# A change to a kernel

A Trainium2 kernel in raw Bass. Each change is traced through the code before it is run; then its result is given, and at the end why.

## The inputs

From the reference program:

~~~python
kernel_name = 'mk_conv_seq_d4_conv_nchw256_r4_f172ab'
~~~

The reference program's inputs, by name, type and shape:

~~~text
x: float32 [8, 64, 16, 16]
L0_conv_Wq: float32 [8, 64]
L0_conv_bq: float32 [8]
L0_conv_Wk: float32 [8, 64]
L0_conv_bk: float32 [8]
L0_conv_Wv: float32 [32, 64]
L0_conv_bv: float32 [32]
L0_conv_Wo: float32 [64, 32]
L0_conv_bo: float32 [64]
L0_conv_gamma: float32 [1]
L1_conv_Wq: float32 [8, 64]
L1_conv_bq: float32 [8]
L1_conv_Wk: float32 [8, 64]
L1_conv_bk: float32 [8]
L1_conv_Wv: float32 [64, 64]
L1_conv_bv: float32 [64]
L2_conv_gamma0: float32 [64]
L2_conv_beta0: float32 [64]
L2_conv_w0: float32 [64, 64, 3, 3]
L2_conv_gamma1: float32 [64]
L2_conv_beta1: float32 [64]
L2_conv_w1: float32 [64, 64, 3, 3]
L3_conv_weight: float32 [4, 4, 16]
L3_conv_bias: float32 [4, 16]
~~~

## The kernel

This version passes the check below. Parts that the changes do not touch are left out, as marked.

~~~python
from contextlib import ExitStack
import concourse.bass as bass
import numpy as np
from concourse import mybir
F32 = mybir.dt.float32
F16 = mybir.dt.float16
BF16 = mybir.dt.bfloat16
U32 = mybir.dt.uint32
ALU = mybir.AluOpType
ACT = mybir.ActivationFunctionType
AX = mybir.AxisListType
P = 128
B, C, H, W = 8, 64, 16, 16
G = 2
PAIRS = B // G
N = H * W
CH = N // P
FREE = PAIRS * N
LAYERS = 2
ITERS = LAYERS * PAIRS
CQ = C // 8
CV = C // 2
PARTS = ((0, 0), (0, 1), (1, 0), (1, 1), (0, 2), (2, 0), (1, 2), (2, 1))
SPLIT = 3
BLOCK = 32
PART_ROWS = (0, 64, 96)
DIRECT = (0, 1)
TAPS = 9
HALF = 512
Q = 4
CJ = C // Q
NTOT = B * N
BN_EPS = 1e-5
M2 = 2
WARM = (4, 6, 2, 4, 1, 13)
LEAD = 5
WARM_START = 6
E_MIN = 3.2e-19
FP16_ROOM = 128.0
(P_BQK0, P_BQK1, P_GAMMA, P_BO, P_BV0, P_BV1, P_BNG0, P_BNB0, P_BNG1, P_BNB1,
 P_BIAS3) = range(11)
P_W3 = 11
P_DIRECT = P_W3 + Q * Q
P_COLS = P_DIRECT + 1
K_ID = 0
K_M2 = K_ID + P
K_FIRST = K_M2 + 1
K_AVG = K_FIRST
K_DIF = K_AVG + P
K_REP = K_DIF + P
K_ONES = K_REP + P
K_MASKJ = K_ONES + P
K_HOT = K_MASKJ + C
K_EXPO = K_HOT + Q
K_EPSN = K_EXPO + Q
K_OWN = K_EPSN + Q * Q
K_COLS = K_OWN + G * P
A_P0, A_V0, A_O0, A_P1, A_V1 = (P * n for n in range(5))
A_COLS = 5 * P
# ... lines 60 to 79 left out
def selectors():
    out = np.zeros((P, 3, P), np.float16)
    out[:, 0] = np.eye(P)
    for g in range(G):
        for n, pair in enumerate(PARTS):
            for o in range(2):
                for ch in range(CQ):
                    row = PART_ROWS[pair[o]] + (o * G + g) * CQ + ch
                    out[row, 1 + o, g * C + n * CQ + ch] = 1.0
    return out
def build(nc, x, attn_w, params, consts, select, conv_w, out):
    with ExitStack() as ctx:
        def sb(name, shape, dt=F32):
            return ctx.enter_context(nc.sbuf_tensor(name, shape, dt))
        def sem(name):
            return ctx.enter_context(nc.semaphore(name))
        xs = [sb(f"x{n}", [P, FREE]) for n in range(LAYERS + 1)]
        aw = sb("aw", [P, A_COLS])
        prm = sb("prm", [P, P_COLS])
        kst = sb("kst", [P, K_COLS])
        half = sb("half", [P, 3, P], F16)
        cw = [sb(f"cw{n}", [P, TAPS, C]) for n in range(2)]
# ... lines 102 to 106 left out
        qk = sb("qk", [P, ITERS, 2, N], BF16)
        vt = sb("vt", [P, 2, CH, P])
        negmax = sb("negmax", [P, 2, G * CH])
        total = sb("total", [P, 2, G * CH])
        lntot = sb("lntot", [P, 2, G * CH])
# ... lines 112 to 115 left out
        stats = [sb(f"stats{n}", [P, 6 * k]) for n, k in ((0, PAIRS), (1, PAIRS))]
        mv = [sb(f"mv{n}", [P, 2]) for n in range(2)]
        npre = sb("npre", [P, 1])
        act_sum = sb("act_sum", [P, 1])
        tap_all = sb("tap_all", [P, C])
        nxm = sb("nxm", [P, 1])
        nscale = sb("nscale", [P, 1])
        rstd = [sb(f"rstd{n}", [P, 1]) for n in range(2)]
        bn_s = [sb(f"bn_s{n}", [P, 1]) for n in range(2)]
        bn_b = [sb(f"bn_b{n}", [P, 1]) for n in range(2)]
        gb_max, gb_room, pow2, ipow2 = (sb(name, [P, 2]) for name in ("gb_max", "gb_room", "pow2", "ipow2"))
        gb = sb("gb", [P, 2, 2])
        sign = [sb(f"sign{n}", [P, TAPS, C]) for n in range(2)]
        taps = [sb(f"taps{n}", [P, TAPS, C], BF16) for n in range(2)]
        wabs = [sb(f"wabs{n}", [P, 1]) for n in range(2)]
        e_floor, einv, eps1 = (sb(name, [P, 1]) for name in ("e_floor", "einv", "eps1"))
        emean = sb("emean", [P, 2])
        zn = [sb(f"zn{n}", [P, 2, N]) for n in range(2)]
        lnvar = [sb(f"lnvar{n}", [P, 1]) for n in range(2)]
        act32 = sb("act32", [P, FREE])
        base = sb("base", [P, N])
        hi = [sb(f"hi{n}", [P, PAIRS, H, W], F16) for n in range(2)]
        lo = [sb(f"lo{n}", [P, PAIRS, H, W], F16) for n in range(2)]
        xc = sb("xc", [P, FREE])
        yc = sb("yc", [P, FREE])
# ... lines 141 to 162 left out
        both = ctx.enter_context(nc.psum_tensor("both", [P, 2, HALF], F32))
        banks = [both[:, n - 2] if n in (2, 3) else
                 ctx.enter_context(nc.psum_tensor(f"bank{n}", [P, HALF], F32)) for n in range(8)]
        GROUPS = 6 * PAIRS
        pb_rep, pb_v, pb_pv = banks[0], banks[1], banks[3]
        pb_s, pb_t = [banks[n] for n in (2, 4, 5)], banks[6:8]
# ... lines 169 to 174 left out
        PIECES = tuple((k, first) for k in (0, 2) for first in (0, P))
# ... lines 176 to 178 left out
        R_COL = 64
# ... lines 180 to 186 left out
        cw_in = [sem(f"cw_in{n}") for n in range(2)]
        wv0_mm, wv0_set, const0_set = sem("wv0_mm"), sem("wv0_set"), sem("const0_set")
        gbo_set = sem("gbo_set")
        proj_mm, part0_out = sem("proj_mm"), sem("part0_out")
        part1_out, part2_out = sem("part1_out"), sem("part2_out")
        rep_mm, qk_out, keys_out = sem("rep_mm"), sem("qk_out"), sem("keys_out")
        v_mm, v_out = sem("v_mm"), sem("v_out")
        s_mm, max_out = sem("s_mm"), sem("max_out")
        total_out, ln_out, shift_out = sem("total_out"), sem("ln_out"), sem("shift_out")
        shift0_out, shift1_out = sem("shift0_out"), sem("shift1_out")
        rows_mm, rows_out = sem("rows_mm"), sem("rows_out")
        shift_set, ones16_set = sem("shift_set"), sem("ones16_set")
        pow2_out = sem("pow2_out")
        t_mm, exp_out = sem("t_mm"), sem("exp_out")
# ... lines 201 to 203 left out
        wabs_out, e_mm = sem("wabs_out"), sem("e_mm")
# ... lines 205 to 232 left out
        block = ctx.enter_context(nc.Block())
        def x_of(i):
            lay, b = divmod(i, PAIRS)
            return xs[lay][:, b * N:(b + 1) * N]
        def wait_x(eng, i):
            if i < PAIRS:
                eng.wait_ge(x_in[i], 16)
            else:
                eng.wait_ge(x_out, i - PAIRS + 1)
        def mixed(i):
            return pb_pv[:, 0:N] if i < ITERS - 1 else pb_rep[:, 0:N]
        def rows_of(i):
            return pb_s[(2 * i + 1) % 3][:, 0:N]
        def lanes(g):
            return slice(g * C, (g + 1) * C)
        def quarter(q):
            return slice(q * N, (q + 1) * N)
        def proj(i):
            return (pb_v if i == 3 else pb_pv)[:, N:2 * N]
        def direct_banks(i):
            return {0: (pb_pv[:, N:2 * N], pb_s[1][:, 0:N]), 1: (banks[7][:, N:2 * N], pb_s[2][:, 0:N])}[i]
        def splits(i):
            return sum(n not in DIRECT for n in range(i))
        def bias_of(i):
            return P_BQK0 if i < PAIRS else P_BQK1
        def tops(t):
            return t.bitcast(BF16)[:, 1::2]
        def shifts_of(i, part):
            return shift[:, i % 2].rearrange("p u (g c) -> p g u c", g=G)[:, :, :, part]
        def shift_tops(i, part):
            view = shift[:, i % 2].bitcast(BF16)
            return view.rearrange("p u (g c) -> p g u c", g=G)[:, :, :, 2 * part + 1]
        def kept(d, size):
            return slice(max(0, -d), size - max(0, d))
        def shifted(d, size):
            return slice(max(0, d), size + min(0, d))
        def result(n, g):
            first = n * N + g * P
            return res[:, first:first + P]
        def img(ap):
            return ap.rearrange("p (r w) -> p r w", r=H)
        @block.sync
        def _(sp):
            sp.dma_start(xs[0][:, quarter(0)], x[:, quarter(0)]).then_inc(x_in[0], 16)
            sp.dma_start(prm[:], params).then_inc(prm_in, 16)
            sp.dma_start(xs[0][:, quarter(1)], x[:, quarter(1)]).then_inc(x_in[1], 16)
            sp.dma_start(xs[0][:, quarter(2)], x[:, quarter(2)]).then_inc(x_in[2], 16)
# ... lines 280 to 283 left out
            for n in range(2):
                sp.dma_start(cw[n][:], conv_w[n].rearrange("p (t c) -> p t c", t=TAPS)).then_inc(cw_in[n], 16)
            sp.dma_start(kst[:, K_FIRST:], consts[:, K_FIRST:]).then_inc(kst_in, 16)
            for n in range(2):
# ... lines 288 to 293 left out
        def _(pool):
            nc.gpsimd.memset(shift[:], 0.0).then_inc(shift_set, 1)
            nc.gpsimd.memset(ones16[:], 1.0).then_inc(ones16_set, 1)
            def parts1(i):
                pool.wait_ge(part0_out, i + 1)
                if splits(i):
                    pool.wait_ge(part1_out, splits(i))
                some = cut[PART_ROWS[1]:P, i]
                nc.gpsimd.tensor_tensor(some, some, tops(some), ALU.subtract).then_inc(part1_out, 1)
            def parts2(i):
                pool.wait_ge(part1_out, splits(i) + 1)
                if splits(i):
                    pool.wait_ge(part2_out, splits(i))
                some = cut[PART_ROWS[2]:P, i]
                nc.gpsimd.tensor_tensor(some, some, tops(some), ALU.subtract).then_inc(part2_out, 1)
            def shifts(i):
                pool.wait_ge(ln_out, i + 1)
                if i == 0:
                    pool.wait_ge(shift_set, 1)
                if i >= 2:
                    pool.wait_ge(rows_mm, i - 1)
                nc.gpsimd.tensor_tensor(shifts_of(i, 0), negmax[:, i % 2].rearrange("p (g u) -> p g u", g=G),
                                        lntot[:, i % 2].rearrange("p (g u) -> p g u", g=G),
                                        ALU.subtract).then_inc(shift0_out, 1)
                pool.wait_ge(shift0_out, i + 1)
                nc.gpsimd.tensor_tensor(shifts_of(i, 1), shifts_of(i, 0), shift_tops(i, 0),
                                        ALU.subtract).then_inc(shift1_out, 1)
                pool.wait_ge(shift1_out, i + 1)
                nc.gpsimd.tensor_tensor(shifts_of(i, 2), shifts_of(i, 1), shift_tops(i, 1),
                                        ALU.subtract).then_inc(shift_out, 1)
            pool.wait_ge(ones16_set, 1)
            parts1(2)
            parts2(2)
            pool.wait_ge(part2_out, 1)
            shifts(0)
            pool.wait_ge(shift_out, 1)
            parts1(3)
            parts2(3)
            pool.wait_ge(part2_out, 2)
            shifts(1)
            pool.wait_ge(shift_out, 2)
            shifts(2)
            pool.wait_ge(shift_out, 3)
            parts1(4)
            parts2(4)
            pool.wait_ge(part2_out, 3)
            shifts(3)
            pool.wait_ge(shift_out, 4)
            parts1(5)
            parts2(5)
            pool.wait_ge(part2_out, 4)
            shifts(4)
            pool.wait_ge(shift_out, 5)
            parts1(6)
            parts2(6)
            pool.wait_ge(part2_out, 5)
            shifts(5)
            pool.wait_ge(shift_out, 6)
            parts1(7)
            parts2(7)
            pool.wait_ge(part2_out, 6)
            pool.wait_ge(prm_in, 16)
            pool.wait_ge(x_out, PAIRS)
            nc.gpsimd.tensor_scalar(base[:], x_of(ITERS - 1), prm[:, P_BV1:P_BV1 + 1], 1.0,
                                    ALU.add, ALU.mult).then_inc(base_out, 1)
            pool.wait_ge(base_out, 1)
            shifts(6)
            pool.wait_ge(shift_out, 7)
            shifts(7)
            pool.wait_ge(shift_out, 8)
            def tap_values(n):
                pool.wait_ge(sign_out, n + 1)
                pool.wait_ge(pow2_out, 1)
                nc.gpsimd.tensor_scalar(taps[n][:], sign[n][:], pow2[:, n:n + 1], 1.0,
                                        ALU.mult, ALU.mult).then_inc(taps_out, 1)
                pool.wait_ge(taps_out, n + 1)
            tap_values(0)
            tap_values(1)
            def epsilon():
                pool.wait_ge(emean_out, 1)
                nc.gpsimd.tensor_scalar(e_floor[:], emean[:, 0:1], E_MIN, 1.0, ALU.max, ALU.mult).then_inc(floor_out, 1)
                pool.wait_ge(floor_out, 1)
# ... lines 376 to 380 left out
                nc.gpsimd.tensor_tensor(stats[1][:, M2:M2 + 1], stats[1][:, M2:M2 + 1], eps1[:],
                                        ALU.add).then_inc(eps1_set, 1)
                nc.gpsimd.tensor_scalar(nscale[:], emean[:, 1:2], -1.0 / N, 1.0, ALU.mult, ALU.mult).then_inc(pivot_set, 1)
                nc.gpsimd.tensor_scalar(nxm[:], mv[0][:, 0:1], -1.0, 1.0, ALU.mult, ALU.mult).then_inc(pivot_set, 1)
                pool.wait_ge(eps1_set, 1)
                pool.wait_ge(pivot_set, 2)
            for n in range(2):
# ... lines 388 to 392 left out
                pool.wait_ge(shift_part, n + 1)
                nc.gpsimd.tensor_tensor(bn_b[n][:], gb[:, n, 1:2], bn_b[n][:], ALU.subtract).then_inc(shift0_set, 1)
                pool.wait_ge(shift0_set, n + 1)
                if n == 0:
                    epsilon()
            pool.wait_ge(pre_out, 1)
            for q in (1, 3):
                nc.gpsimd.tensor_scalar(xc[:, quarter(q)], xs[LAYERS][:, quarter(q)], npre[:], 1.0,
                                        ALU.add, ALU.mult).then_inc(xc_pool, 1)
            pool.wait_ge(xc_pool, 2)
            pivot = tt[:].rearrange("p i r -> p (i r)")[:, ::2 * Q + 1]
            def power(j):
                nc.gpsimd.tensor_tensor(roots[:, j:j + 1], pivot[:, j:j + 1], kst[:, K_EXPO + j:K_EXPO + j + 1],
                                        ALU.pow).then_inc(root_out, 1)
                pool.wait_ge(root_out, 1 if j == 0 else 2)
            pool.wait_ge(a_out, 1)
            power(0)
# ... lines 410 to 414 left out
        def _(act):
# ... lines 416 to 419 left out
            def first_bias():
                nc.scalar.activation(gbo[:], prm[:, P_BO:P_BO + 1], ACT.Identity,
                                     scale=prm[:, P_GAMMA:P_GAMMA + 1]).then_inc(gbo_set, 1)
            def value_weights():
                act.wait_ge(wv0_mm, 1)
                nc.scalar.activation(wv0[:], pb_e[:, 0:P], ACT.Identity,
                                     scale=prm[:, P_GAMMA:P_GAMMA + 1]).then_inc(wv0_set, 1)
            def value_bias():
                act.wait_ge(gbo_set, 1)
                nc.scalar.activation(const0[:], pb_e[:, P:P + 1], ACT.Identity, scale=prm[:, P_GAMMA:P_GAMMA + 1],
                                     bias=gbo[:]).then_inc(const0_set, 1)
            def first_values():
                act.wait_ge(v_mm, 1)
                act.wait_ge(part0_out, PAIRS)
                nc.scalar.activation(vt[:, 0], pb_v[:, 0:CH * P].rearrange("p (t c) -> p t c", t=CH),
                                     ACT.Identity).then_inc(v_out, 1)
            def direct_keys(i):
                act.wait_ge(proj_mm, i + 1)
                nc.scalar.activation(fp_qk[:, DIRECT.index(i), 1], direct_banks(i)[1][lanes(1)], ACT.Identity,
                                     bias=prm[lanes(1), P_DIRECT:P_DIRECT + 1]).then_inc(keys_out, 1)
            def totals(i, g, halves=range(CH)):
                if i >= 2:
                    act.wait_ge(shift_out, i - 1)
                act.wait_ge(max_out, 2 * i + g + 1)
                for t in halves:
                    n = g * CH + t
                    part = pb_s[(2 * i + g) % 3][:, t * N:(t + 1) * N]
                    nc.scalar.activation(part, part, ACT.Exp,
                                         bias=negmax[:, i % 2, n:n + 1],
                                         accum_out=total[:, i % 2, n:n + 1]).then_inc(total_out, 1)
            def logs(i):
                act.wait_ge(total_out, 4 * i + 4)
                nc.scalar.activation(lntot[:, i % 2, :], total[:, i % 2, :], ACT.Ln).then_inc(ln_out, 1)
            def signs(n):
                act.wait_ge(cw_in[n], 16)
                nc.scalar.activation(sign[n][:], cw[n][:], ACT.Sign).then_inc(sign_out, 1)
            def exps(i, images=range(G)):
                if i >= 2:
                    act.wait_ge(pv_mm, i - 1)
                for g in images:
                    act.wait_ge(t_mm, 2 * i + g + 1)
                    nc.scalar.activation(probs[:, i % 2, g], pb_t[g][:].rearrange("p (t n) -> p t n", t=CH),
                                         ACT.Exp).then_inc(exp_out, 1)
            def shift_rows(i):
                act.wait_ge(rows_mm, i + 1)
                if i >= 2:
                    act.wait_ge(t_mm, 2 * (i - 1))
                nc.scalar.activation(shift_t[:, i % 2, :], rows_of(i), ACT.Identity).then_inc(rows_out, 1)
            first_bias()
# ... lines 469 to 477 left out
            logs(1)
            first_values()
            exps(0)
            totals(2, 0)
            totals(2, 1)
            logs(2)
            exps(1)
            totals(3, 0)
            shift_rows(2)
            totals(3, 1)
            logs(3)
            exps(2)
            shift_rows(3)
            totals(4, 0)
            totals(4, 1)
            logs(4)
            exps(3)
            shift_rows(4)
            totals(5, 0)
            totals(5, 1)
            logs(5)
            exps(4)
            totals(6, 0)
            totals(6, 1)
            logs(6)
            exps(5)
            totals(7, 0)
            totals(7, 1)
            logs(7)
            exps(6)
            exps(7)
            signs(0)
            signs(1)
            act.wait_ge(last_stats, 1)
            nc.scalar.activation(xs[LAYERS][:, quarter(PAIRS - 1)], mixed(ITERS - 1), ACT.Identity).then_inc(x_last, 1)
            act.wait_ge(x_last, 1)
            for n in range(2):
                if n == 1:
                    act.wait_ge(tap_mm, 1)
                    nc.scalar.activation(tap_all[:], pb_taps, ACT.Identity).then_inc(tap_sum_out, 1)
                act.wait_ge(var_out, n + 1)
                nc.scalar.activation(lnvar[n][:], mv[n][:, 1:2], ACT.Ln).then_inc(lnvar_out, 1)
                act.wait_ge(lnvar_out, n + 1)
                nc.scalar.activation(rstd[n][:], lnvar[n][:], ACT.Exp, scale=-0.5).then_inc(rstd_out, 1)
                act.wait_ge(rstd_out, n + 1)
                for q in range(2):
                    act.wait_ge(z_out, 2 * n + q + 1)
                    out_hi = hi[n][:, q].rearrange("p r w -> p (r w)")
                    if n == 1 and q == 1:
                        nc.scalar.activation(out_hi, zn[n][:, q], ACT.Relu, scale=rstd[n][:], bias=gb[:, n, 1:2],
                                             accum_out=act_sum[:]).then_inc(hi_act, 1)
                    else:
                        nc.scalar.activation(out_hi, zn[n][:, q], ACT.Relu, scale=rstd[n][:],
                                             bias=gb[:, n, 1:2]).then_inc(hi_act, 1)
                act.wait_ge(shift0_set, n + 1)
                for q in range(2, PAIRS):
# ... lines 534 to 536 left out
                    nc.scalar.activation(act32[:, quarter(q)], src, ACT.Relu, scale=bn_s[n][:],
                                         bias=bn_b[n][:]).then_inc(act_out, 1)
                if n == 0:
                    act.wait_ge(e_mm, 1)
# ... lines 541 to 543 left out
            nc.scalar.activation(npre[:], pb_pivot, ACT.Identity, scale=nscale[:],
                                 bias=nxm[:]).then_inc(pre_out, 1)
            act.wait_ge(pre_out, 1)
            for q in range(0, PAIRS, 2):
                nc.scalar.activation(xc[:, quarter(q)], xs[LAYERS][:, quarter(q)], ACT.Identity,
                                     bias=npre[:]).then_inc(xc_out, 1)
            for q in range(PAIRS - 1):
                act.wait_ge(yt_mm, q + 1)
# ... lines 552 to 557 left out
            for q in range(2):
                nc.scalar.activation(zc[:, quarter(q)], yc[:, quarter(q)], ACT.Identity,
                                     bias=dmean[:]).then_inc(zc_out, 1)
            act.wait_ge(pivot_out, 1)
            nc.scalar.activation(lnp1[:], tt[:, 1, 1:2], ACT.Ln).then_inc(lnp1_out, 1)
# ... lines 563 to 572 left out
            for q in range(2, PAIRS):
                nc.scalar.activation(zc[:, quarter(q)], yc[:, quarter(q)], ACT.Identity,
                                     bias=dmean[:]).then_inc(zc_out, 1)
            for n in range(len(PIECES)):
                act.wait_ge(fin_mm, 2 * n + 1)
                nc.scalar.activation(result(n, 0), pb_out[n][0][:, 0:P], ACT.Identity,
                                     bias=prm[:, P_BIAS3:P_BIAS3 + 1]).then_inc(res_act, 1)
        @block.tensor
        def _(pe):
            mm = nc.tensor.matmul
            ident = kst[:, K_ID:K_ID + P]
            def value_weights():
                pe.wait_ge(vo0_in, 16)
                pe.wait_ge(prm_in, 16)
                mm(pb_e[:, 0:P], aw[0:C, A_V0:A_V0 + P], aw[0:C, A_O0:A_O0 + P], start=True, stop=True)
                mm(pb_e[:, P:P + 1], aw[0:C, A_O0:A_O0 + P], prm[0:C, P_BV0:P_BV0 + 1],
                   start=True, stop=True).then_inc(wv0_mm, 1)
            one = nc.const_aps.tensor(1.0, (P, 1), BF16)
            filler, filled = one.to_broadcast([P, P]), one.to_broadcast([P, HALF])
            def keep_warm(count, bank=pb_warm):
                for _ in range(count):
                    for h in range(2):
                        mm(bank[lanes(h)], filler[:, lanes(h)], filled, start=True, stop=True)
            def project(i):
                wait_x(pe, i)
                if i in (0, PAIRS):
                    pe.wait_ge(p0_in if i == 0 else aw1_in, 16)
                if i >= 2:
                    pe.wait_ge(part0_out, i - 1 if i < PAIRS else i)
                w = A_P0 if i < PAIRS else A_P1
                if i in DIRECT:
                    for r in range(P // BLOCK):
                        first = w + r * CQ
                        to = slice(r * BLOCK, (r + 1) * BLOCK)
                        last = mm(direct_banks(i)[r // G][to], aw[:, first:first + BLOCK], x_of(i), start=True, stop=True)
                else:
                    for h in range(2):
                        last = mm(proj(i)[lanes(h)], aw[:, w + h * C:w + (h + 1) * C], x_of(i), start=True, stop=True)
                last.then_inc(proj_mm, 1)
            def replicate(i):
                pe.wait_ge(part2_out, splits(i) + 1)
                if splits(i):
                    pe.wait_ge(qk_out, splits(i))
                else:
                    pe.wait_ge(half_in, 16)
                for o in range(2):
                    for h in range(2):
                        last = mm(pb_rep[lanes(h), o * N:(o + 1) * N], half[:, 1 + o, lanes(h)], tops(cut[:, i]),
                                  start=True, stop=True)
                last.then_inc(rep_mm, 1)
            def values(i):
                wait_x(pe, i)
                if i >= 1:
                    pe.wait_ge(v_out, i)
                if i == 0:
                    pe.wait_ge(wv0_set, 1)
                wv = wv0[:] if i < PAIRS else aw[:, A_V1:A_V1 + P]
                for t in range(CH):
                    for h in range(2):
                        cols = t * P + h * C
                        last = mm(pb_v[lanes(h), t * P:(t + 1) * P], x_of(i)[:, cols:cols + C], wv,
                                  start=True, stop=True)
                last.then_inc(v_mm, 1)
            def direct_scores(i, images):
                pe.wait_ge(part0_out, i + 1)
                pe.wait_ge(keys_out, DIRECT.index(i) + 1)
                for g in images:
                    if 2 * i + g >= 3:
                        pe.wait_ge(total_out, CH * (2 * i + g - 2))
                q, k = (fp_qk[:, DIRECT.index(i), o] for o in range(2))
                for t in range(CH):
                    for g in images:
                        rows = slice(BLOCK * g, BLOCK * g + CQ)
                        last = mm(pb_s[(2 * i + g) % 3][:, t * N:(t + 1) * N], q[rows, t * P:(t + 1) * P], k[rows],
                                  start=True, stop=True)
                        if t == CH - 1:
                            last.then_inc(s_mm, 1)
            def scores(i):
                pe.wait_ge(qk_out, splits(i) + 1)
                if i >= 2:
                    pe.wait_ge(rows_out, i - 1)
                for g in range(G):
                    unit = 2 * i + g
                    if unit >= 3:
                        pe.wait_ge(total_out, CH * (unit - 2))
                for t in range(CH):
                    for g in range(G):
                        rows = slice(C * g, C * (g + 1))
                        last = mm(pb_s[(2 * i + g) % 3][:, t * N:(t + 1) * N], qk[rows, i, 0, t * P:(t + 1) * P],
                                  qk[rows, i, 1, :], start=True, stop=True)
                        if t == CH - 1:
                            last.then_inc(s_mm, 1)
            def scores_t(i):
                if i == 0:
                    pe.wait_ge(part0_out, 2)
                    pe.wait_ge(ones16_set, 1)
                    pe.wait_ge(const0_set, 1)
                else:
                    pe.wait_ge(exp_out, 2 * i)
                for t in range(CH):
                    for g in range(G):
                        if i in DIRECT:
                            q, k = (fp_qk[BLOCK * g:BLOCK * g + CQ, DIRECT.index(i), o] for o in range(2))
                            mm(pb_t[g][:, t * N:(t + 1) * N], k[:, t * P:(t + 1) * P], q, start=(t == 0), stop=False,
                               skip_group_check=True)
                            continue
                        rows = slice(C * g, C * (g + 1))
                        mm(pb_t[g][:, t * N:(t + 1) * N], qk[rows, i, 1, t * P:(t + 1) * P],
                           qk[rows, i, 0, :], start=(t == 0), stop=False, skip_group_check=True)
            def add_shifts(i):
                pe.wait_ge(rows_out, i + 1)
                for g in range(G):
                    rows = slice(C * g, C * (g + 1))
                    mm(pb_t[g][:].rearrange("p (t n) -> p t n", t=CH), ones16[rows, :],
                       shift_t[rows, i % 2, :].unsqueeze(1).to_broadcast([C, CH, N]),
                       start=False, stop=True, skip_group_check=True).then_inc(t_mm, 1)
            def shifts_to_rows(i):
                pe.wait_ge(shift_out, i + 1)
                tops = shift[:, i % 2].bitcast(BF16)
                for u in range(CH):
                    for h in range(2):
                        last = mm(rows_of(i)[lanes(h), u * P:(u + 1) * P], tops[:, u, P * h + 1:P * (h + 1):2],
                                  half[:, 0, :], start=True, stop=True)
                last.then_inc(rows_mm, 1)
            def last_shortcut():
                pe.wait_ge(base_out, 1)
                pe.wait_ge(id_in, 16)
                pe.wait_ge(qk_out, splits(ITERS))
                for h in range(2):
                    mm(mixed(ITERS - 1)[lanes(h)], ident[:, lanes(h)], base[:], start=True, stop=False,
                       skip_group_check=True)
            def mix(i):
                pe.wait_ge(v_out, i + 1)
                if i < ITERS - 1:
                    pe.wait_ge(part0_out, min(max(i + 4, PAIRS), ITERS))
                    if i >= 1:
                        pe.wait_ge(x_out, i)
                for g in range(G):
                    pe.wait_ge(exp_out, 2 * i + g + 1)
                    for t in range(CH):
                        last = mm(mixed(i)[g * C:(g + 1) * C], vt[:, i % 2, t, g * C:(g + 1) * C],
                                  probs[:, i % 2, g, t, :], start=(t == 0 and i < ITERS - 1), stop=(t == CH - 1),
                                  skip_group_check=(i == ITERS - 1))
                last.then_inc(pv_mm, 1)
# ... lines 717 to 735 left out
            scores_t(1)
            scores(3)
            add_shifts(1)
            project(4)
            values(2)
            shifts_to_rows(2)
            mix(1)
            scores_t(2)
            add_shifts(2)
            replicate(4)
            project(5)
            scores(4)
            values(3)
            shifts_to_rows(3)
            scores_t(3)
            mix(2)
            replicate(5)
            add_shifts(3)
            project(6)
            scores(5)
            shifts_to_rows(4)
            scores_t(4)
            mix(3)
            replicate(6)
            add_shifts(4)
            project(7)
            scores(6)
            values(4)
            shifts_to_rows(5)
            scores_t(5)
            replicate(7)
            add_shifts(5)
            values(5)
            scores(7)
            mix(4)
            shifts_to_rows(6)
            scores_t(6)
            last_shortcut()
            values(6)
            add_shifts(6)
            mix(5)
            values(7)
            shifts_to_rows(7)
            scores_t(7)
            add_shifts(7)
            mix(6)
            mix(7)
            def combine(n, some):
                cols = slice(some.start * 6, some.stop * 6)
                for other in range(2):
                    for g in range(G):
                        h = 1 - g if other else g
                        own = K_OWN + g * P + h * C
                        last = mm(both[lanes(h), 1 - other, cols], kst[lanes(g), own:own + C],
                                  stats[n][lanes(g), cols], start=True, stop=True)
                if some.stop == PAIRS:
                    last.then_inc(comb_mm, 1)
            order = [4] + [k for k in range(TAPS) if k != 4]
            def inputs_ready(n, q, part):
                if part == 1:
                    pe.wait_ge(lo_out, n * PAIRS + q + 1)
                elif q < 2:
                    pe.wait_ge(hi_act, 2 * n + q + 1)
                else:
                    pe.wait_ge(hi_dve, 2 * n + q - 1)
# ... lines 801 to 814 left out
            def conv_steps(n, steps):
                runs = [[(q, part, k) for q in range(first, PAIRS, 2) for part in range(2) for k in range(TAPS)]
                        for first in range(2)]
                for at in steps:
                    if at < len(runs[0]):
                        conv_tap(n, *runs[0][at])
                    if at >= LEAD:
                        conv_tap(n, *runs[1][at - LEAD])
            STEPS = 2 * 2 * TAPS + LEAD
            def transposed(q):
                pe.wait_ge(yc_out, q + 1)
                for k in range(2):
                    col = (2 * q + k) * P
                    last = nc.tensor.transpose(pb_yt[q][:, k * P:(k + 1) * P], yc[:, col:col + P], ident)
                last.then_inc(yt_mm, 1)
            def gram(q):
                if q == PAIRS - 1:
                    pe.wait_ge(yt_dve, 1)
                else:
                    pe.wait_ge(yt_out, q + 1)
                for k in range(2 * q, 2 * q + 2):
                    for g in range(G):
                        last = mm(pb_gram[lanes(g), 0:C], yt[:, k, g, 0:C], yt[:, k, g, :],
                                  start=(k == 0), stop=(k == FREE // P - 1), skip_group_check=True)
                if q == PAIRS - 1:
                    last.then_inc(gram_mm, 1)
            pe.wait_ge(kst_in, 16)
            pe.wait_ge(x_out, ITERS - 1)
            pe.wait_ge(stats0_out, PAIRS - 1)
            combine(0, range(PAIRS - 1))
            pe.wait_ge(last_stats, 1)
            combine(0, range(PAIRS - 1, PAIRS))
            pe.wait_ge(wabs_out, 2)
            for n in range(2):
                last = mm(pb_mean[:, n:n + 1], kst[:, K_ONES:K_ONES + P], wabs[n][:],
# ... lines 850 to 900 left out
        def _(dve):
            ve = nc.vector
            steps = [0]
            def step(ins):
                ins.then_inc(dve_step, 1)
                steps[0] += 1
                dve.wait_ge(dve_step, steps[0])
            dve.wait_ge(prm_in, 16)
            def powers_of_two():
                both_gb = prm[:, P_BNG0:P_BNG0 + 4].rearrange("p (n k) -> p n k", n=2)
                step(ve.tensor_reduce(gb_max[:], both_gb, AX.X, ALU.max, apply_absolute_value=True))
                step(ve.tensor_scalar(gb_room[:], gb_max[:], 1e-30, 1.0 / FP16_ROOM, ALU.max, ALU.mult))
                step(ve.tensor_scalar(pow2[:].bitcast(U32), gb_room[:].bitcast(U32), 0x7F800000, None,
                                      ALU.bitwise_and))
                ve.reciprocal(ipow2[:], pow2[:]).then_inc(pow2_out, 1)
                dve.wait_ge(pow2_out, 1)
                step(ve.tensor_tensor(gb[:], both_gb, ipow2[:].unsqueeze(2).to_broadcast([P, 2, 2]), ALU.mult))
            def weight_sum(n):
                dve.wait_ge(cw_in[n], 16)
                ve.tensor_reduce(wabs[n][:], cw[n][:], AX.XY, ALU.add,
                                 apply_absolute_value=True).then_inc(wabs_out, 1)
            def maxima(i, g):
                if i >= 2:
                    dve.wait_ge(shift_out, i - 1)
                dve.wait_ge(s_mm, 2 * i + g + 1)
                ve.tensor_reduce(negmax[:, i % 2, g * CH:(g + 1) * CH],
                                 pb_s[(2 * i + g) % 3][:].rearrange("p (t n) -> p t n", t=CH),
                                 AX.X, ALU.max, negate=True).then_inc(max_out, 1)
            def first_parts(i):
                dve.wait_ge(proj_mm, i + 1)
                if i == 3:
                    dve.wait_ge(v_mm, 1)
                bias = bias_of(i)
                ve.tensor_scalar(cut[:, i], proj(i), prm[:, bias:bias + 1], None, ALU.add).then_inc(part0_out, 1)
            def direct_queries(i):
                dve.wait_ge(proj_mm, i + 1)
                ve.tensor_scalar(fp_qk[:, DIRECT.index(i), 0], direct_banks(i)[0][lanes(0)],
                                 prm[lanes(0), P_DIRECT:P_DIRECT + 1], None, ALU.add).then_inc(part0_out, 1)
            def queries_keys(i):
                dve.wait_ge(rep_mm, splits(i) + 1)
                ve.tensor_copy(qk[:, i].rearrange("p o n -> p (o n)"), pb_rep[:]).then_inc(qk_out, 1)
            def values_out(i):
                dve.wait_ge(v_mm, i + 1)
                if i >= 2:
                    dve.wait_ge(pv_mm, i - 1)
                ve.tensor_copy(vt[:, i % 2],
                               pb_v[:, 0:CH * P].rearrange("p (t c) -> p t c", t=CH)).then_inc(v_out, 1)
            def shift_rows(i):
                dve.wait_ge(rows_mm, i + 1)
                if i >= 2:
                    dve.wait_ge(t_mm, 2 * (i - 1))
                ve.tensor_copy(shift_t[:, i % 2, :], rows_of(i)).then_inc(rows_out, 1)
            def add_shortcut(i):
                lay, b = divmod(i, PAIRS)
                dve.wait_ge(pv_mm, i + 1)
                if i == 0:
                    dve.wait_ge(const0_set, 1)
                const = const0[:] if lay == 0 else prm[:, P_BV1:P_BV1 + 1]
                cols = slice(b * N, (b + 1) * N)
                ve.scalar_tensor_tensor(xs[lay + 1][:, cols], mixed(i), const, xs[lay][:, cols],
                                        ALU.add, ALU.add).then_inc(x_out, 1)
            def statistics(b):
                dve.wait_ge(x_out, ITERS - PAIRS + b + 1)
                some = stats[0][:, 6 * b:6 * b + 6]
                ve.bn_stats(some, xs[LAYERS][:, b * N:(b + 1) * N]).then_inc(stats0_out if b else stats0_raw, 1)
                if b == 0:
                    dve.wait_ge(stats0_raw, 1)
                    ve.tensor_scalar(some[:, M2:M2 + 1], some[:, M2:M2 + 1], BN_EPS * PAIRS * N, None,
                                     ALU.add).then_inc(stats0_out, 1)
            powers_of_two()
            direct_queries(0)
# ... lines 972 to 991 left out
            queries_keys(4)
            first_parts(5)
            maxima(4, 0)
            maxima(4, 1)
            values_out(3)
            add_shortcut(2)
            queries_keys(5)
            first_parts(6)
            maxima(5, 0)
            maxima(5, 1)
            add_shortcut(3)
            queries_keys(6)
            first_parts(7)
            maxima(6, 0)
            maxima(6, 1)
            values_out(4)
            shift_rows(5)
            queries_keys(7)
            values_out(5)
            maxima(7, 0)
            maxima(7, 1)
            shift_rows(6)
            add_shortcut(4)
            values_out(6)
            statistics(0)
            add_shortcut(5)
            shift_rows(7)
            values_out(7)
            weight_sum(0)
            statistics(1)
            add_shortcut(6)
            weight_sum(1)
            statistics(2)
            dve.wait_ge(pv_mm, ITERS)
            ve.bn_stats(stats[0][:, 6 * 3:], mixed(ITERS - 1)).then_inc(last_stats, 1)
            ve.tensor_copy(tt[:, :, Q:2 * Q],
                           prm[:, P_W3:P_W3 + Q * Q].rearrange("p (i r) -> p i r", i=Q)).then_inc(w3_set, 1)
            dve.wait_ge(last_stats, 1)
            dve.wait_ge(kst_in, 16)
            def flat(t, n, q):
                return t[n][:, q].rearrange("p r w -> p (r w)")
            def first_line(n, q):
                ve.tensor_scalar(act32[:, quarter(q)], zn[n][:, q], rstd[n][:], gb[:, n, 1:2],
                                 ALU.mult, ALU.add).then_inc(line_out, 1)
            def first_low(n, q):
                dve.wait_ge(line_out, 2 * n + q + 1)
                dve.wait_ge(hi_act, 2 * n + q + 1)
                ve.scalar_tensor_tensor(flat(lo, n, q), act32[:, quarter(q)], 0.0, flat(hi, n, q),
                                        ALU.max, ALU.subtract).then_inc(lo_out, 1)
            def later_inputs(n, q):
                dve.wait_ge(act_out, 2 * n + q - 1)
                ve.tensor_copy(flat(hi, n, q), act32[:, quarter(q)]).then_inc(hi_dve, 1)
                dve.wait_ge(hi_dve, 2 * n + q - 1)
                ve.tensor_tensor(flat(lo, n, q), act32[:, quarter(q)], flat(hi, n, q),
                                 ALU.subtract).then_inc(lo_out, 1)
            def conv0_statistics(q):
                dve.wait_ge(conv_mm, q + 1)
                ve.bn_stats(stats[1][:, 6 * q:6 * q + 6], pb_conv[0][q][:, 0:N]).then_inc(stats_out, 1)
# ... lines 1050 to 1075 left out
            for q in range(PAIRS):
                dve.wait_ge(conv_mm, PAIRS + q + 1)
                dve.wait_ge(xc_pool if q % 2 else xc_out, q // 2 + 1)
                ve.scalar_tensor_tensor(yc[:, quarter(q)], pb_conv[1][q][:, 0:N], emean[:, 1:2],
                                        xc[:, quarter(q)], ALU.mult, ALU.add,
                                        accum_out=sums[:, q:q + 1]).then_inc(yc_out, 1)
            dve.wait_ge(yc_out, PAIRS)
            step(ve.tensor_reduce(sum_all[:], sums[:], AX.X, ALU.add))
            ve.tensor_scalar(sum_q[:], hot, sum_all[:], None, ALU.mult).then_inc(sum_out, 1)
            dve.wait_ge(yt_mm, PAIRS)
            ve.tensor_copy(yt[:, 6:8], pb_yt[3][:, 0:2 * P].rearrange("p (k g c) -> p k g c", k=2, g=G)).then_inc(yt_dve, 1)
# ... lines 1087 to 1099 left out
            rep = pb_small[:, R_COL:R_COL + Q * Q].rearrange("p (i r) -> p i r", i=Q)
            ve.tensor_tensor(tt[:, :, 0:Q], rep, dd[:], ALU.subtract).then_inc(a_out, 1)
            dve.wait_ge(a_out, 1)
            def products(j):
                left, cols = Q - 1 - j, 2 * Q - 1 - j
                row = tt[:, j:j + 1, j + 1:].to_broadcast([P, left, cols])
                lij = tt[:, j, j + 1:Q].unsqueeze(2).to_broadcast([P, left, cols])
                return tt[:, j + 1:, j + 1:], upd[:, j + 1:, j + 1:], row, lij
            below, some, row, lij = products(0)
            step(ve.tensor_tensor(some, row, lij, ALU.mult))
            ve.scalar_tensor_tensor(below, below, tt[:, 0, 0:1], some,
                                    ALU.mult, ALU.subtract).then_inc(pivot_out, 1)
            for j in range(1, Q - 1):
                below, some, row, lij = products(j)
# ... lines 1114 to 1118 left out
                ve.scalar_tensor_tensor(below, some, inv[:, j:j + 1], below,
                                        ALU.mult, ALU.add).then_inc(pivot_out, 1)
            dve.wait_ge(pivot_out, Q - 1)
            dve.wait_ge(hot_out, 1)
# ... lines 1123 to 1130 left out
            for n in range(len(PIECES)):
                dve.wait_ge(fin_mm, 2 * n + 2)
                ve.tensor_scalar(result(n, 1), pb_out[n][1][:, 0:P], prm[:, P_BIAS3:P_BIAS3 + 1], None,
                                 ALU.add).then_inc(res_dve, 1)
def kernel(**inputs):
    import concourse.bacc as bacc
    from concourse.bass_utils import run_bass_kernel_spmd
    a = {name: np.asarray(v) for name, v in inputs.items()}
    def halves(m):
        return np.concatenate([m, m], axis=0)
    def diagonal(m, rows=C):
        out = np.zeros((P, P), m.dtype)
        out[0:m.shape[0], 0:m.shape[1]] = m
        out[rows:rows + m.shape[0], C:C + m.shape[1]] = m
        return out
    x = a["x"].reshape(G, PAIRS, C, N).transpose(0, 2, 1, 3).reshape(P, FREE)
    def projection(wq, wk):
        out = np.zeros((P, P // BLOCK, 2, G, CQ), wq.dtype)
        for g in range(G):
            rows = slice(g * C, (g + 1) * C)
            out[rows, :, 0, g] = wq.T[:, None, :]
            out[rows, :, 1, g] = wk.T[:, None, :]
        return out.reshape(P, P)
# ... lines 1154 to 1156 left out
        projection(a["L1_conv_Wq"], a["L1_conv_Wk"]),
        diagonal(a["L1_conv_Wv"].T)], axis=1)
    params = np.zeros((P, P_COLS), np.float32)
    for lay, col in enumerate((P_BQK0, P_BQK1)):
        both = np.concatenate([a[f"L{lay}_conv_b{o}"] for o in "qqkk"])
        params[:, col] = np.concatenate([both] * (P // BLOCK))
    for g in range(G):
        params[g * CV:(g + 1) * CV, P_BV0] = a["L0_conv_bv"]
    params[:, P_GAMMA] = a["L0_conv_gamma"][0]
    for col, name in ((P_BO, "L0_conv_bo"), (P_BV1, "L1_conv_bv"), (P_BNG0, "L2_conv_gamma0"),
                      (P_BNB0, "L2_conv_beta0"), (P_BNG1, "L2_conv_gamma1"), (P_BNB1, "L2_conv_beta1")):
        params[:, col] = halves(a[name])
    for r in range(P // BLOCK):
        params[r * BLOCK:r * BLOCK + CQ, P_DIRECT] = a["L0_conv_bk" if r // G else "L0_conv_bq"]
    params[:, P_BIAS3] = halves(a["L3_conv_bias"].reshape(C))
    w3 = a["L3_conv_weight"].transpose(2, 1, 0).reshape(CJ, Q * Q)
    params[:, P_W3:P_W3 + Q * Q] = np.concatenate([w3] * (G * Q), axis=0)
    conv_w = [halves(a[f"L2_conv_w{n}"].reshape(C, C, TAPS).transpose(1, 2, 0).reshape(C, TAPS * C))
              for n in range(2)]
    nc = bacc.Bacc("TRN2", target_bir_lowering=False, num_devices=1)
    arrays = {"x_in": x, "attn_w": attn_w, "params": params, "consts": constants(),
              "select": selectors().reshape(P, 3 * P),
              "conv_w0": conv_w[0], "conv_w1": conv_w[1]}
    arrays = {name: np.ascontiguousarray(v) for name, v in arrays.items()}
    t = {name: nc.dram_tensor(name, v.shape, mybir.dt.from_np(v.dtype), kind="ExternalInput").ap()
         for name, v in arrays.items()}
    out = nc.dram_tensor("out", (P, FREE), F32, kind="ExternalOutput").ap()
# ... lines 1184 to 1191 left out
~~~

## The check

Each version is built for the chip and then run in the instruction-level simulator with its race detector on. The run must end, and the outputs must be finite and agree with the reference within bounds. A version can fail by a data race, a semaphore race, a deadlock, NaN or inf, wrong values, a read of memory that it has not written, or a refusal by the build. The simulator fills memory that was never written with NaN and refuses most reads of bytes that still belong to an earlier tile.

## Change 1, to the kernel above

~~~diff
--- before.py
+++ after.py
@@ -24,7 +24,7 @@
 SPLIT = 3
 BLOCK = 32
 PART_ROWS = (0, 64, 96)
-DIRECT = (0, 1)
+DIRECT = (0, 1, 7)
 TAPS = 9
 HALF = 512
 Q = 4
@@ -41,7 +41,7 @@
  P_BIAS3) = range(11)
 P_W3 = 11
 P_DIRECT = P_W3 + Q * Q
-P_COLS = P_DIRECT + 1
+P_COLS = P_DIRECT + LAYERS
 K_ID = 0
 K_M2 = K_ID + P
 K_FIRST = K_M2 + 1
@@ -125,6 +125,7 @@
         bn_b = [sb(f"bn_b{n}", [P, 1]) for n in range(2)]
         gb_max, gb_room, pow2, ipow2 = (sb(name, [P, 2]) for name in ("gb_max", "gb_room", "pow2", "ipow2"))
         gb = sb("gb", [P, 2, 2])
+        mag = {0: sb("mag0", [P, TAPS, C])}
         sign = [sb(f"sign{n}", [P, TAPS, C]) for n in range(2)]
         taps = [sb(f"taps{n}", [P, TAPS, C], BF16) for n in range(2)]
         wabs = [sb(f"wabs{n}", [P, 1]) for n in range(2)]
@@ -250,7 +251,10 @@
         def proj(i):
             return (pb_v if i == 3 else pb_pv)[:, N:2 * N]
         def direct_banks(i):
-            return {0: (pb_pv[:, N:2 * N], pb_s[1][:, 0:N]), 1: (banks[7][:, N:2 * N], pb_s[2][:, 0:N])}[i]
+            return {0: (pb_pv[:, N:2 * N], pb_s[1][:, 0:N]), 1: (banks[7][:, N:2 * N], pb_s[2][:, 0:N]),
+                    7: (pb_pv[:, N:2 * N], pb_v[:, N:2 * N])}[i]
+        def direct_bias(i, o):
+            return prm[lanes(o), P_DIRECT + i // PAIRS:P_DIRECT + i // PAIRS + 1]
         def splits(i):
             return sum(n not in DIRECT for n in range(i))
         def bias_of(i):
@@ -349,9 +353,6 @@
             pool.wait_ge(part2_out, 5)
             shifts(5)
             pool.wait_ge(shift_out, 6)
-            parts1(7)
-            parts2(7)
-            pool.wait_ge(part2_out, 6)
             pool.wait_ge(prm_in, 16)
             pool.wait_ge(x_out, PAIRS)
             nc.gpsimd.tensor_scalar(base[:], x_of(ITERS - 1), prm[:, P_BV1:P_BV1 + 1], 1.0,
@@ -359,8 +360,6 @@
             pool.wait_ge(base_out, 1)
             shifts(6)
             pool.wait_ge(shift_out, 7)
-            shifts(7)
-            pool.wait_ge(shift_out, 8)
             def tap_values(n):
                 pool.wait_ge(sign_out, n + 1)
                 pool.wait_ge(pow2_out, 1)
@@ -436,7 +435,7 @@
             def direct_keys(i):
                 act.wait_ge(proj_mm, i + 1)
                 nc.scalar.activation(fp_qk[:, DIRECT.index(i), 1], direct_banks(i)[1][lanes(1)], ACT.Identity,
-                                     bias=prm[lanes(1), P_DIRECT:P_DIRECT + 1]).then_inc(keys_out, 1)
+                                     bias=direct_bias(i, 1)).then_inc(keys_out, 1)
             def totals(i, g, halves=range(CH)):
                 if i >= 2:
                     act.wait_ge(shift_out, i - 1)
@@ -453,6 +452,9 @@
             def signs(n):
                 act.wait_ge(cw_in[n], 16)
                 nc.scalar.activation(sign[n][:], cw[n][:], ACT.Sign).then_inc(sign_out, 1)
+            def magnitudes(n):
+                act.wait_ge(cw_in[n], 16)
+                nc.scalar.activation(mag[n][:], cw[n][:], ACT.Abs, accum_out=wabs[n][:]).then_inc(wabs_out, 1)
             def exps(i, images=range(G)):
                 if i >= 2:
                     act.wait_ge(pv_mm, i - 1)
@@ -487,27 +489,30 @@
             totals(3, 1)
             logs(3)
             exps(2)
+            totals(4, 0)
             shift_rows(3)
-            totals(4, 0)
             totals(4, 1)
             logs(4)
             exps(3)
+            totals(5, 0)
             shift_rows(4)
-            totals(5, 0)
             totals(5, 1)
             logs(5)
-            exps(4)
+            exps(4, (0,))
+            direct_keys(7)
+            exps(4, (1,))
             totals(6, 0)
             totals(6, 1)
             logs(6)
+            totals(7, 0)
             exps(5)
-            totals(7, 0)
             totals(7, 1)
             logs(7)
             exps(6)
+            signs(0)
             exps(7)
-            signs(0)
             signs(1)
+            magnitudes(0)
             act.wait_ge(last_stats, 1)
             nc.scalar.activation(xs[LAYERS][:, quarter(PAIRS - 1)], mixed(ITERS - 1), ACT.Identity).then_inc(x_last, 1)
             act.wait_ge(x_last, 1)
@@ -745,8 +750,8 @@
             replicate(4)
             project(5)
             scores(4)
+            shifts_to_rows(3)
             values(3)
-            shifts_to_rows(3)
             scores_t(3)
             mix(2)
             replicate(5)
@@ -760,24 +765,23 @@
             add_shifts(4)
             project(7)
             scores(6)
+            shifts_to_rows(5)
+            direct_scores(7, range(G))
             values(4)
-            shifts_to_rows(5)
             scores_t(5)
-            replicate(7)
+            last_shortcut()
             add_shifts(5)
             values(5)
-            scores(7)
             mix(4)
             shifts_to_rows(6)
             scores_t(6)
-            last_shortcut()
+            add_shifts(6)
             values(6)
-            add_shifts(6)
             mix(5)
-            values(7)
             shifts_to_rows(7)
             scores_t(7)
             add_shifts(7)
+            values(7)
             mix(6)
             mix(7)
             def combine(n, some):
@@ -935,7 +939,7 @@
             def direct_queries(i):
                 dve.wait_ge(proj_mm, i + 1)
                 ve.tensor_scalar(fp_qk[:, DIRECT.index(i), 0], direct_banks(i)[0][lanes(0)],
-                                 prm[lanes(0), P_DIRECT:P_DIRECT + 1], None, ALU.add).then_inc(part0_out, 1)
+                                 direct_bias(i, 0), None, ALU.add).then_inc(part0_out, 1)
             def queries_keys(i):
                 dve.wait_ge(rep_mm, splits(i) + 1)
                 ve.tensor_copy(qk[:, i].rearrange("p o n -> p (o n)"), pb_rep[:]).then_inc(qk_out, 1)
@@ -945,6 +949,19 @@
                     dve.wait_ge(pv_mm, i - 1)
                 ve.tensor_copy(vt[:, i % 2],
                                pb_v[:, 0:CH * P].rearrange("p (t c) -> p t c", t=CH)).then_inc(v_out, 1)
+            def last_shifts():
+                i = ITERS - 1
+                dve.wait_ge(ln_out, ITERS)
+                dve.wait_ge(rows_mm, i - 1)
+                ve.tensor_tensor(shifts_of(i, 0), negmax[:, i % 2].rearrange("p (g u) -> p g u", g=G),
+                                 lntot[:, i % 2].rearrange("p (g u) -> p g u", g=G),
+                                 ALU.subtract).then_inc(shift0_out, 1)
+                dve.wait_ge(shift0_out, ITERS)
+                ve.tensor_tensor(shifts_of(i, 1), shifts_of(i, 0), shift_tops(i, 0),
+                                 ALU.subtract).then_inc(shift1_out, 1)
+                dve.wait_ge(shift1_out, ITERS)
+                ve.tensor_tensor(shifts_of(i, 2), shifts_of(i, 1), shift_tops(i, 1),
+                                 ALU.subtract).then_inc(shift_out, 1)
             def shift_rows(i):
                 dve.wait_ge(rows_mm, i + 1)
                 if i >= 2:
@@ -1001,27 +1018,26 @@
             maxima(5, 1)
             add_shortcut(3)
             queries_keys(6)
-            first_parts(7)
+            direct_queries(7)
             maxima(6, 0)
             maxima(6, 1)
+            shift_rows(5)
+            maxima(7, 0)
             values_out(4)
-            shift_rows(5)
-            queries_keys(7)
+            maxima(7, 1)
             values_out(5)
-            maxima(7, 0)
-            maxima(7, 1)
             shift_rows(6)
             add_shortcut(4)
             values_out(6)
             statistics(0)
+            last_shifts()
             add_shortcut(5)
             shift_rows(7)
             values_out(7)
-            weight_sum(0)
             statistics(1)
             add_shortcut(6)
+            statistics(2)
             weight_sum(1)
-            statistics(2)
             dve.wait_ge(pv_mm, ITERS)
             ve.bn_stats(stats[0][:, 6 * 3:], mixed(ITERS - 1)).then_inc(last_stats, 1)
             ve.tensor_copy(tt[:, :, Q:2 * Q],
@@ -1166,8 +1182,9 @@
     for col, name in ((P_BO, "L0_conv_bo"), (P_BV1, "L1_conv_bv"), (P_BNG0, "L2_conv_gamma0"),
                       (P_BNB0, "L2_conv_beta0"), (P_BNG1, "L2_conv_gamma1"), (P_BNB1, "L2_conv_beta1")):
         params[:, col] = halves(a[name])
-    for r in range(P // BLOCK):
-        params[r * BLOCK:r * BLOCK + CQ, P_DIRECT] = a["L0_conv_bk" if r // G else "L0_conv_bq"]
+    for lay in range(LAYERS):
+        for r in range(P // BLOCK):
+            params[r * BLOCK:r * BLOCK + CQ, P_DIRECT + lay] = a[f"L{lay}_conv_b{'qk'[r // G]}"]
     params[:, P_BIAS3] = halves(a["L3_conv_bias"].reshape(C))
     w3 = a["L3_conv_weight"].transpose(2, 1, 0).reshape(CJ, Q * Q)
     params[:, P_W3:P_W3 + Q * Q] = np.concatenate([w3] * (G * Q), axis=0)
~~~

### Trace

**Step 1. The diff in order.**
- `DIRECT` gains 7, and `P_COLS` goes from 28 to 29.
- New `mag[0]`, 9·64·4 = 2304 B per partition.
- `direct_banks(7)` is bank 3 and bank 1, columns 256..511. `direct_bias` picks the bias column by layer.
- GpSimd loses `parts1(7)`, `parts2(7)`, `shifts(7)` and their waits.
- ScalarE gains `direct_keys(7)` and `magnitudes(0)`. `shift_rows(3)`, `shift_rows(4)`, `totals(7, 0)` and `signs(0)` change places.
- TensorE: `replicate(7)` goes and `scores(7)` becomes `direct_scores(7, range(G))`, right behind `shifts_to_rows(5)`. `last_shortcut`, some `values` calls, `shifts_to_rows(3)` and `add_shifts(6)` move.
- VectorE gains `direct_queries(7)` and `last_shifts`, loses `first_parts(7)`, `queries_keys(7)` and `weight_sum(0)`, and is reordered.
- The host fills both bias columns.

**Step 2. Operands of the new projection.** `project(7)` uses `w = A_P1` with `first = w + r * CQ`. Each 32-column group of the packing holds q g0, q g1, k g0, k g1, eight columns each. So r = 0..3 puts these at the head of partitions 0, 32, 64 and 96. The host writes the biases at `r * BLOCK`, column `P_DIRECT + lay`, and `direct_bias(7, o)` reads lay 1. The values match. The declaration of `fp_qk` is left out, so its third slot cannot be checked.

**Step 3. Do banks 3 and 1 collide in `project(7)`?** It waits `x_out >= 4`, so `add_shortcut(3)` has finished reading bank 3. Bank 1 was read by `values_out(3)`; `mix(3)`, earlier on TensorE, waits `v_out >= 4`. Afterwards `mix(4)` waits `part0_out >= 8`, which is `direct_queries(7)`. `values(4)` follows `direct_scores(7)`, which waits `keys_out >= 3`. Both banks are guarded on both sides.

**Step 4. Counts after the removals.** `splits(8)` is 5. `last_shortcut` waits `qk_out >= 5`, met by `queries_keys(6)`, so bank 0 is free for its write. `part0_out` still reaches 8: two direct, five parts, one direct. `wabs_out` still reaches 2, once from ScalarE and once from VectorE, and TensorE waits for both.

**Step 5. Can VectorE's increments in `last_shifts` stand in for GpSimd's?** GpSimd waits `shift0_out >= 7` in `shifts(6)`. VectorE reaches `last_shifts` only after `shift_rows(6)`, which waits `rows_mm >= 7`. That comes from `shifts_to_rows(6)`, which waits `shift_out >= 7`, the end of `shifts(6)`. So the increments are ordered. Slot 1 of `shift` was last read by `shifts_to_rows(5)`, covered by `rows_mm >= 6`.

**Step 6. Which bank does each user of `pb_s` take?** Unit 2i+g takes `pb_s[(2 * i + g) % 3]`, and `rows_of(i)` takes `pb_s[(2 * i + 1) % 3][:, 0:N]`.
- `rows_of(3)`: index 7 % 3 = 1. Next score unit there is 10, in `scores(5)`, which waits `rows_out >= 4`.
- `rows_of(4)`: 9 % 3 = 0. Next unit is 12, in `scores(6)`, which waits `rows_out >= 5`.
- `rows_of(5)`: 11 % 3 = 2, bank 5. Next unit is 14, image 0 of i = 7, also index 2.

The old `scores(7)` had `if i >= 2: pe.wait_ge(rows_out, i - 1)`, so `rows_out >= 6`: `shift_rows(5)` had read bank 5.

**Step 7. Does `direct_scores(7)` wait for that read?** Its waits are `part0_out >= 8`, `keys_out >= 3`, then `total_out >= 2·12 = 24` for unit 14 and `>= 26` for unit 15. There is no `rows_out` wait among them.

TensorE's order is now `shifts_to_rows(5)`, `direct_scores(7)`. The first writes bank 5 columns 0..255 and increments `rows_mm` to 6. The second, at t = 0, g = 0, writes the same columns. The reader is VectorE's `shift_rows(5)`: `ve.tensor_copy(shift_t[:, i % 2, :], rows_of(i))`.

**Step 8. Could another wait order it indirectly?** `part0_out = 8` comes from `direct_queries(7)`, which VectorE issues before `maxima(6, 0)` and so before `shift_rows(5)`. `keys_out = 3` comes from ScalarE after `exps(4, (0,))`, which needs `t_mm >= 9` and nothing of rows 5. `total_out = 26` is `totals(6, 0)`, needing `max_out >= 13`, which is `maxima(6, 0)`; it also needs `shift_out >= 5`.

VectorE then still has `maxima(6, 1)` and `shift_rows(5)` to do. `shifts_to_rows(5)` waits `shift_out >= 6`, from GpSimd's `shifts(5)`, with no dependence on the copy. Nothing makes the overwrite follow the read. The rows of i = 5 can be replaced by scores of i = 7, and TensorE's write can meet VectorE's read in one bank and the same quadrants. The Trainium skill's PSUM page asks for semaphore guards by bank × quadrant, since the chip does not arbitrate.

**Step 9. Does the circle close into a deadlock first?** `shift_rows(5)` needs `t_mm >= 8`, given by `add_shifts(3)`. `totals(7, 0)` before `exps(5)` needs `max_out >= 15`, from scores issued before `add_shifts(5)`. `shift_rows(3)` after `totals(4, 0)` is fine, as `scores(4)` precedes `shifts_to_rows(3)`. `last_shifts` needs `ln_out = 8`, whose maxima VectorE issued earlier. `last_shortcut` needs `base_out`, which needs `shifts(5)` and `x_out >= 4`, both earlier. No cycle appears.

**Step 10. Remaining places.** `magnitudes(0)` waits `cw_in[0]` and sums absolute values over the same 576 elements as the old reduction. `exps(4)` split in two keeps `exp_out` in order. The SBUF total cannot be formed from the printed lines.

**Step 11. Weighing.** The one fault found is the lost `rows_out >= 6` between VectorE's read of `rows_of(5)` and TensorE's write of unit 14 in bank 5. No chain of waits replaces it, and the missing order holds on every schedule, so the race detector should report it before output values are compared. The forecast is a data race.

Verdict before the run: it fails with a data race (chance of passing: 4 in 100).

### Result

The version failed with a data race.

~~~text
PsumBankConflict: PSUM bank conflict (core 0): PE WRITE(bank5) and the earlier DVE READ(bank5) both use PSUM bank 5, partitions 0-31, and nothing orders them: the earlier instruction is DVE instruction #42 and engine PE is only synchronized with DVE instructions through #40.
Prior Instruction I-1369 : DVE TensorCopy wait:S[t_mm]>=8 out=[dt.bfloat16@shift_t_set+256:[[512, 128], [1, 256]]] in=[dt.float32@bank5_set:[[512, 128], [1, 256]]]  update:S[rows_out]++1
Current Instruction I-713 :  PE Matmult wait:S[total_out]>=26 out=[dt.float32@bank5_set:[[512, 128], [1, 256]]] in=[dt.float32@fp_qk_set+1280:[[1536, 8], [1, 256]], dt.float32@fp_qk_set+1024:[[1536, 8], [1, 128]]] start_tensor_calc=True stop_tensor_calc=True tile_size=(32, 128) tile_position=(0, 0) 
~~~

## Trying a fix

Steps 6 to 8 found this fault. The DVE TensorCopy into `shift_t` is `shift_rows(5)`, behind `t_mm >= 8`; the PE Matmult is `direct_scores(7)`, unit 15's wait `total_out >= 26` leading into unit 14's first write of bank5. A repair can supply `rows_out >= 6`, as `scores(7)` did.

~~~diff
--- before.py
+++ after.py
@@ -642,4 +642,6 @@
                 pe.wait_ge(part0_out, i + 1)
                 pe.wait_ge(keys_out, DIRECT.index(i) + 1)
+                if i >= 2:
+                    pe.wait_ge(rows_out, i - 1)
                 for g in images:
                     if 2 * i + g >= 3:
~~~

`rows_out >= 6` puts the matmul after `shift_rows(5)`. `add_shifts(4)` already waits for five counts, so the sixth is that copy. The copy needs `t_mm >= 8` and `rows_mm >= 6`, both issued earlier on TensorE, and VectorE reaches it before `maxima(7, 0)`, so no circle closes. The message's `fp_qk` row stride of 1536 fits three slots. What remains is a second fault behind this one, in the reordered tail or in left-out lines. Chance of passing: 87 in 100.

The patched version passed the check.

The pass bears out that `rows_out` >= 6 orders the write of unit 14 behind `shift_rows(5)`, with no deadlock and no second fault that the check reports; the patched version was not run on a chip. The patch cures the fault and adds little order beyond it: bank 5 is the first that `direct_scores(7, range(G))` writes. It gives up the overlap of that call with the copy, and keeps the direct iteration and the new order.

## Why change 1 failed

The deciding rule is bank ordering: the skill's PSUM page says that TensorE and VectorE in one bank and quadrant must be ordered by a semaphore. Before the change, `add_shifts(5)`, ahead of the old `scores(7)` on TensorE, already waited `rows_out >= 6`, and `pe.wait_ge(rows_out, i - 1)` in the old `scores(7)` asked for the same order; `direct_scores(7)` has no such wait and stands ahead of `add_shifts(5)`. A chip would be exposed as well, to `PSUM_COLLISION` or to rows overwritten by scores; not run.

The trace in hindsight. The forecast was right, by the true cause; steps 6 to 8 decided it. The run also settles step 2's open doubt about the left-out `fp_qk` declaration: a row of 1536 elements holds three slots of 2·256, and offsets 1024 and 1280 are the third slot's queries and keys. Step 9's finding of no deadlock was on paper only when the first run stopped at the conflict. The patched version ran to the end in the same TensorE order with one wait more, which bears it out.

To carry over. When a call is replaced by a variant with its own waits, list each wait the old one carried and what it protected. Where PSUM banks rotate by index, recompute which reader of the same bank the new writer must follow.
